# A change to a kernel

A Trainium2 kernel in Tile for eight cores. Each change is traced through the code before it is run; then its result is given, and at the end why.

## The inputs

From the reference program:

~~~python
kernel_name = 'mk_audio_tower_d2_tok_audfeat4096_r4_3700bc'
~~~

The reference program's inputs, by name, type and shape, before any split over the cores:

~~~text
x: bfloat16 [16, 64, 2048]
L0_tok_conv_in_w: bfloat16 [128, 64, 7]
L0_tok_dw_w: bfloat16 [128, 1, 5]
L0_tok_dw_b: bfloat16 [128]
L0_tok_pw_w: bfloat16 [128, 128, 1]
L0_tok_gn1_w: bfloat16 [128]
L0_tok_gn1_b: bfloat16 [128]
L0_tok_gn2_w: bfloat16 [128]
L0_tok_gn2_b: bfloat16 [128]
L0_attn_Wq: bfloat16 [4096, 1024]
L0_attn_Wk: bfloat16 [1024, 1024]
L0_attn_Wv: bfloat16 [1024, 1024]
L0_attn_Wo: bfloat16 [1024, 4096]
L0_ffn_route_w: bfloat16 [8, 1024]
L0_ffn_A: bfloat16 [8, 16, 1024]
L0_ffn_Bw: bfloat16 [8, 1024, 16]
L1_ffn_W: bfloat16 [1024, 1024]
L1_ffn_b: bfloat16 [1024]
L1_ffn_Wq: bfloat16 [256, 1024]
L1_ffn_Wk: bfloat16 [256, 1024]
L1_ffn_A: bfloat16 [8, 16, 1024]
L1_ffn_Bm: bfloat16 [8, 1024, 16]
~~~

## The kernel

This version passes the check below.

~~~python
import contextlib
import ml_dtypes
import numpy as np
import concourse.bass as bass
import concourse.tile as tile
from concourse import mybir
from concourse.libnrt import PhysicalAddress, get_dma_mask_from_physical, logical_to_physical_core_id
F32 = mybir.dt.float32
BF = mybir.dt.bfloat16
I32 = mybir.dt.int32
U32 = mybir.dt.uint32
ALU = mybir.AluOpType
ACT = mybir.ActivationFunctionType
AX = mybir.AxisListType
GROUPS = [list(range(8))]
ALL = ("core_a", "core_b", "hbm")
EPS = 1e-5
RSQRT_MAGIC = 520030195.48
RSQRT_C0 = (0.5 * 0.5 ** (1.0 / 3.0)) ** (1.0 / 3.0)
D = 1024
def input_shard_spec():
    return {
        "x": (ALL, None, None),
        "L0_attn_Wq": (ALL, None),
        "L0_attn_Wk": (ALL, None),
        "L0_attn_Wv": (ALL, None),
        "L0_attn_Wo": (None, ALL),
        "L0_ffn_A": (ALL, None, None),
        "L0_ffn_Bw": (None, ALL, None),
        "L1_ffn_W": (ALL, None),
        "L1_ffn_Wq": (ALL, None),
        "L1_ffn_Wk": (ALL, None),
        "L1_ffn_A": (ALL, None, None),
        "L1_ffn_Bm": (None, ALL, None),
    }
def _consts():
    bf = ml_dtypes.bfloat16
    t = np.arange(128, dtype=np.float64)
    inv = 1.0 / 500000.0 ** (np.arange(0, 128, 2, dtype=np.float64) / 128)
    ang = np.concatenate([inv, inv])[:, None] * t[None, :]
    cos, sin = np.cos(ang) * 128.0 ** -0.25, np.sin(ang) * 128.0 ** -0.25
    sgn = np.where(np.arange(128) < 64, 1.0, -1.0)[:, None]
    sq = np.concatenate([np.eye(128), cos, sin, sin * sgn], axis=1)
    n = np.arange(512)
    even, odd = np.arange(0, 512, 2), np.arange(1, 512, 2)
    cols = []
    for f in (even, odd):
        th = 2 * np.pi * ((n[:, None] * f[None, :]) % D) / D
        fc, fs = np.cos(th), np.sin(th)
        if f[0] == 0:
            fc[:, 0] = (-1.0) ** n
        cols += [fc, fs]
    fwd = np.concatenate(cols, axis=1).reshape(4, 128, D).transpose(1, 0, 2).reshape(128, 4 * D)
    lag = np.arange(1, 513)
    f = np.concatenate([even, odd])
    inv_c = np.cos(2 * np.pi * ((f[:, None] * lag[None, :]) % D) / D) * (2.0 / D)
    inv_c[0] = (-1.0) ** lag / D
    inv_c = inv_c.reshape(4, 128, 512).transpose(1, 0, 2).reshape(128, 2048)
    return sq.astype(bf), fwd.astype(bf), inv_c.astype(bf)
def kernel(tc, ins, outs):
    nc = tc.nc
    out = outs[0]
    sq_np, fwd_np, inv_np = _consts()
    sq_d = nc.inline_tensor(sq_np, name="c_sq")
    fwd_d = nc.inline_tensor(fwd_np, name="c_fwd")
    inv_d = nc.inline_tensor(inv_np, name="c_inv")
    zd = [nc.dram_tensor(f"zd{b}", [128 * 2048, 1], BF) for b in range(2)]
    with (
        tc.sbuf_pool(name="const", bufs=1) as cp,
        tc.sbuf_pool(name="big", bufs=1) as big,
        tc.sbuf_pool(name="src", bufs=1) as sp,
        tc.sbuf_pool(name="keep", bufs=1) as kp,
        tc.sbuf_pool(name="small", bufs=4) as sm,
        tc.psum_pool(name="ps", bufs=6) as pm,
        tc.psum_pool(name="pt", bufs=2) as pt,
    ):
        def psum():
            return pm.tile([128, 512], F32, name="m", tag="m")
        def psum_t():
            return pt.tile([128, 1024], BF, name="t", tag="t")
        def rsqrt_steps(z, v, neg_var=False):
            ve = sm.tile([128, 1], F32, name="ve")
            t = sm.tile([128, 1], F32, name="tt")
            if neg_var:
                nc.vector.tensor_scalar(ve[:], v, 0.0, EPS, ALU.min, ALU.subtract)
            else:
                nc.vector.tensor_scalar(ve[:], v, -1.0, EPS, ALU.mult, ALU.subtract)
            yield
            nc.vector.tensor_scalar(z[:].bitcast(I32), ve[:].bitcast(I32), -0.5, RSQRT_MAGIC, ALU.mult, ALU.add)
            yield
            c = RSQRT_C0
            for _ in range(2):
                nc.vector.scalar_tensor_tensor(t[:], z[:], ve[:], z[:], ALU.mult, ALU.mult)
                yield
                nc.vector.scalar_tensor_tensor(z[:], t[:], 3.0 * c * c, z[:], ALU.add, ALU.mult)
                yield
                c = 2.0 * c ** 3
        def rsqrt(v, neg_var=False):
            z = sm.tile([128, 1], F32, name="z")
            run(rsqrt_steps(z, v, neg_var))
            return z
        def stats(chunks):
            st = sm.tile([128, 4, 6], F32, name="st")
            for i, c in enumerate(chunks):
                nc.vector.bn_stats(st[:, i, :], c)
            mv = sm.tile([128, 2], F32, name="mv")
            nc.vector.bn_aggr(mv[:], st[:, : len(chunks), :].rearrange("p a b -> p (a b)"))
            return mv
        def run(*gens):
            live = list(gens)
            while live:
                live = [g for g in live if next(g, live) is not live]
        def transpose8(xn, dst3):
            for half in range(2):
                p = psum_t()
                for k in range(4):
                    c = half * 512 + k * 128
                    nc.tensor.transpose(p[:, k * 128:(k + 1) * 128], xn[:, c:c + 128], ident)
                copy = nc.scalar.copy if half else nc.vector.tensor_copy
                copy(dst3[:, half * 4:half * 4 + 4, :], p[:, 0:512].rearrange("p (k t) -> p k t", k=4))
        x2t = kp.tile([128, 2, 2056], BF, name="x2t", tag="x2")
        nc.vector.memset(x2t[:, :, 0:4], 0.0)
        nc.vector.memset(x2t[:, :, 2048:2056], 0.0)
        warm = cp.tile([1, 2], F32, name="warm")
        nc.vector.memset(warm[:], 0.0)
        wz = kp.tile([128, 512], BF, name="wz", tag="pe", bufs=3)
        nc.gpsimd.memset(wz[:], 0.0)
        csq = cp.tile([128, 512], BF, name="csq")
        nc.sync.dma_start(csq[:, 0:128], sq_d[:, 0:128])
        wc = kp.tile([128, 64, 7], BF, name="wc", tag="qb", bufs=2)
        nc.scalar.dma_start(wc[:], ins["L0_tok_conv_in_w"][:, :, :])
        nc.sync.dma_start(x2t[0:64, 0, 3:2051], ins["x"][0, :, :])
        nc.scalar.dma_start(x2t[64:128, 0, 2:2050], ins["x"][0, :, :])
        pw = kp.tile([128, 128], BF, name="pw")
        nc.scalar.dma_start(pw[:], ins["L0_tok_pw_w"][:, :, 0])
        kvraw = kp.tile([128, 2, 1024], BF, name="kvraw", tag="v")
        nc.sync.dma_start(kvraw[:, 0, :], ins["L0_attn_Wk"][:, :])
        nc.scalar.dma_start(kvraw[:, 1, :], ins["L0_attn_Wv"][:, :])
        nc.sync.dma_start(x2t[0:64, 1, 3:2051], ins["x"][1, :, :])
        nc.scalar.dma_start(x2t[64:128, 1, 2:2050], ins["x"][1, :, :])
        nc.sync.dma_start(csq[:, 128:512], sq_d[:, 128:512])
        ident = csq[:, 0:128]
        cosT = csq[:, 128:256]
        sinT = csq[:, 256:384]
        sinS = csq[:, 384:512]
        dww = cp.tile([128, 5], BF, name="dww")
        nc.gpsimd.dma_start(dww[:], ins["L0_tok_dw_w"][:, 0, :])
        prm = cp.tile([128, 5], BF, name="prm")
        for i, nm in enumerate(["dw_b", "gn1_w", "gn1_b", "gn2_w", "gn2_b"]):
            nc.gpsimd.dma_start(prm[:, i:i + 1], ins[f"L0_tok_{nm}"][:].rearrange("(p o) -> p o", o=1))
        oT0 = sp.tile([128, 8192 // 2], BF, name="oT0", tag="oT0")
        qraw = oT0[:].rearrange("p (a f) -> p a f", a=4)
        for i in range(2):
            nc.sync.dma_start(qraw[:, 2 * i:2 * i + 2, :], ins["L0_attn_Wq"][i * 256:(i + 1) * 256, :].rearrange("(a p) f -> p a f", p=128))
        bw_raw = kp.tile([128, 2, 8, 16], BF, name="bw_raw")
        for i, nm in enumerate(["L0_ffn_Bw", "L1_ffn_Bm"]):
            nc.scalar.dma_start(bw_raw[:, i, :, :], ins[nm].rearrange("e o r -> o e r"))
        wraw = kp.tile([128, 1024], BF, name="wraw", tag="xn", bufs=2)
        nc.sync.dma_start(wraw[:], ins["L1_ffn_W"][:, :])
        fraw = kp.tile([128, 1024], BF, name="fraw", tag="xn", bufs=2)
        nc.gpsimd.dma_start(fraw[0:32, :], ins["L1_ffn_Wq"][:, :])
        nc.gpsimd.dma_start(fraw[32:64, :], ins["L1_ffn_Wk"][:, :])
        nc.gpsimd.dma_start(fraw[64:80, :], ins["L1_ffn_A"][0, :, :])
        nc.gpsimd.dma_start(fraw[80:96, :], ins["L0_ffn_A"][0, :, :])
        rw_raw = kp.tile([64, 128], BF, name="rw_raw")
        nc.scalar.dma_start(rw_raw[:], ins["L0_ffn_route_w"].rearrange("e (k p) -> (e k) p", p=128))
        prf = cp.tile([128, 5], F32, name="prf")
        ones = cp.tile([128, 128], F32, name="ones")
        nc.vector.memset(ones[:], 1.0 / 128.0)
        iota8 = cp.tile([128, 8], F32, name="iota8")
        nc.gpsimd.iota(iota8[:], pattern=[[1, 8]], base=0, channel_multiplier=0, allow_small_or_imprecise_dtypes=True)
        rowoff = cp.tile([128, 2], F32, name="rowoff")
        nc.gpsimd.iota(rowoff[:], pattern=[[1022, 2]], base=1, channel_multiplier=2048, allow_small_or_imprecise_dtypes=True)
        nc.gpsimd.tensor_copy(prf[:], prm[:])
        mA = big.tile([128, 6, 8, 128], BF, name="mA", tag="O0")
        mKV = mA[:, 0:2]
        mQ = mA[:, 2:6]
        mO = sp.tile([128, 4, 1024], BF, name="mO", tag="mO")
        mL = sp.tile([128, 2048], BF, name="mL", tag="mL")
        def wtrans(dst, raw, evac=None):
            p = psum_t()
            for k in range(8):
                nc.tensor.transpose(p[:, k * 128:(k + 1) * 128], raw(k), ident)
            done = lambda evac: evac(dst, p[:].rearrange("p (k o) -> p k o", k=8))
            return done(evac) if evac else done
        def sends(items):
            with tc.collective(replica_groups=GROUPS, shared_outs=[d for d, _ in items], sems=len(items)) as cc:
                incs = [
                    cc.remote_dma_broadcast_einops(d, s, remote_sem=sem, repeat="R p f -> S p R f")
                    for (d, s), sem in zip(items, cc.sems)
                ]
                for (d, _), sem, inc in zip(items, cc.sems, incs):
                    cc.wait_inc(sem, inc, acquire=[d])
        eKV = big.tile([128, 8, 2048], BF, name="eKV", tag="KV")
        eQ = [big.tile([128, 8, 2048], BF, name=f"eQ{i}", tag=f"Q{i}") for i in range(2)]
        eO = [None, None]
        def group_affine(mv, gamma, beta, s, bb, bias=None, idle=0):
            if bias is not None:
                nc.vector.tensor_tensor(mv[:, 0:1], mv[:, 0:1], bias, ALU.add)
                yield
            nc.vector.scalar_tensor_tensor(mv[:, 1:2], mv[:, 0:1], mv[:, 0:1], mv[:, 1:2], ALU.mult, ALU.add)
            p = psum_t()[:].bitcast(F32)
            for _ in range(idle):
                nc.tensor.matmul(p[:, 256:512], wz[:, 0:128], wz[:, 0:256], start=True, stop=True)
            nc.tensor.matmul(p[:, 0:2], ones[:], mv[:], start=True, stop=True)
            yield
            tot = sm.tile([128, 2], F32, name="tot")
            nc.vector.tensor_copy(tot[:], p[:, 0:2])
            yield
            var = sm.tile([128, 1], F32, name="var")
            nc.vector.scalar_tensor_tensor(var[:], tot[:, 0:1], tot[:, 0:1], tot[:, 1:2], ALU.mult, ALU.subtract)
            shift = sm.tile([128, 1], F32, name="shift")
            if bias is not None:
                nc.vector.tensor_tensor(shift[:], bias, tot[:, 0:1], ALU.subtract)
            else:
                nc.vector.tensor_scalar(shift[:], tot[:, 0:1], -1.0, None, ALU.mult)
            yield
            r = sm.tile([128, 1], F32, name="z")
            steps = rsqrt_steps(r, var[:], neg_var=True)
            next(steps)
            nc.vector.tensor_tensor(shift[:], shift[:], gamma, ALU.mult)
            yield
            yield from steps
            nc.vector.tensor_tensor(s[:], r[:], gamma, ALU.mult)
            nc.vector.scalar_tensor_tensor(bb[:], shift[:], r[:], beta, ALU.mult, ALU.add)
        h = [None, None]
        def conv1_mm(b, c, p):
            for m in range(4):
                nc.tensor.matmul(p[:], wcT[:, m, :], x2t[:, b, c * 512 + 2 * m:c * 512 + 2 * m + 512], start=(m == 0), stop=(m == 3))
        def affine_tiles():
            return sm.tile([128, 1], F32, name="gs"), sm.tile([128, 1], F32, name="gb")
        def conv1_gn(mv, s, bb):
            return group_affine(mv, prf[:, 1:2], prf[:, 2:3], s, bb)
        def conv1_pad(b):
            g = kp.tile([128, 2, 1028], BF, name=f"g{b}", tag=f"g{b}")
            nc.vector.memset(g[:, :, 0:1], 0.0)
            nc.vector.memset(g[:, :, 1025:1028], 0.0)
            return g
        def conv1_act(g, pc, s, bb, cs):
            for c in cs:
                nc.scalar.activation(
                    g[:, :, 256 * c + 1:256 * c + 257], pc[c][:].rearrange("p (t r) -> p r t", r=2),
                    ACT.Gelu, bias=bb[:], scale=s[:])
        def conv2_mm(g, c, p):
            for k in range(5):
                o = c * 512 + k // 2
                nc.tensor.matmul(p[:], w2[:, k, :], g[:, k % 2, o:o + 512], start=(k == 0), stop=(k == 4))
        def warmup(n):
            p = psum_t()[:].bitcast(F32)
            for _ in range(n):
                nc.tensor.matmul(p[:], wz[:, 0:128], wz[:], start=True, stop=True)
        def bn(st, i, p):
            nc.vector.bn_stats(st[:, i, :], p[:])
        def bn_sum(st, n):
            mv = sm.tile([128, 2], F32, name="mv")
            nc.vector.bn_aggr(mv[:], st[:, 0:n, :].rearrange("p a b -> p (a b)"))
            return mv
        def conv2_gn(mv, s, bb, idle=0):
            return group_affine(mv, prf[:, 3:4], prf[:, 4:5], s, bb, cbias[:], idle)
        def conv2_act(b, pc, s, bb):
            h[b] = kp.tile([128, 1024], F32, name=f"h{b}", tag=f"h{b}")
            for c in range(2):
                nc.scalar.activation(h[b][:, c * 512:(c + 1) * 512], pc[c][:], ACT.Gelu, bias=bb[:], scale=s[:])
        def norm(b, xn):
            mv = stats([h[b][:, 0:512], h[b][:, 512:1024]])
            yield
            r = sm.tile([128, 1], F32, name="z")
            yield from rsqrt_steps(r, mv[:, 1:2])
            for c in range(2):
                cols = slice(c * 512, (c + 1) * 512)
                nc.vector.tensor_scalar(xn[:, cols], h[b][:, cols], mv[:, 0:1], r[:], ALU.subtract, ALU.mult)
        def qtrans(a, evac):
            wtrans(mQ[:, a], lambda k: qraw[:, a, k * 128:(k + 1) * 128], evac)
        def otrans(i, evac):
            wtrans(mO[:, i, :].rearrange("p (k o) -> p k o", k=8), lambda k: oraw[:, k, i * 128:(i + 1) * 128], evac)
        dve, act = nc.vector.tensor_copy, nc.scalar.copy
        PE_ORDER = {mybir.EngineType.PE}
        ORDERED = {mybir.EngineType.PE, mybir.EngineType.Activation, mybir.EngineType.DVE}
        kvv = eKV[:].rearrange("p r (a k d) -> p r a k d", a=2, k=8)
        def rope_parts(p):
            qb = kp.tile([128, 512], BF, name="qb", tag="qb", bufs=2)
            nc.scalar.copy(qb[:], p[:])
            qc = kp.tile([128, 512], BF, name="qc", bufs=4)
            qs = kp.tile([128, 512], BF, name="qs", bufs=4)
            q3 = qb[:].rearrange("p (a t) -> p a t", a=4)
            nc.vector.tensor_tensor(qc[:].rearrange("p (a t) -> p a t", a=4), q3, cosT.unsqueeze(1).to_broadcast([128, 4, 128]), ALU.mult)
            nc.vector.tensor_tensor(qs[:].rearrange("p (a t) -> p a t", a=4), q3, sinT.unsqueeze(1).to_broadcast([128, 4, 128]), ALU.mult)
            return qc, qs
        def kproj_mm(p, b, j, heads):
            for i in heads:
                for k in range(8):
                    nc.tensor.matmul(p[:, i * 128:(i + 1) * 128], kvv[:, 4 * j + i, 0, k, :], xnT[:, k, b * 128:(b + 1) * 128], start=(k == 0), stop=(k == 7))
        def kproj_out(p):
            kb = kp.tile([128, 4, 128], BF, name="kb", tag="qb", bufs=2)
            nc.scalar.copy(kb[:], p[:].rearrange("p (a t) -> p a t", a=4))
            return kb
        def kproj(b, j):
            p = psum()
            kproj_mm(p, b, j, range(4))
            return kproj_out(p)
        def krope(b, j, kb):
            kc = kp.tile([128, 4, 128], BF, name="kc", tag="qc", bufs=4)
            sw = kp.tile([128, 4, 128], BF, name="sw", tag="qs", bufs=4)
            nc.vector.tensor_tensor(kc[:], kb[:], cosT.unsqueeze(1).to_broadcast([128, 4, 128]), ALU.mult)
            lo, hi = slice(0, 64), slice(64, 128)
            for src, dst in ((lo, hi), (hi, lo)):
                nc.vector.tensor_tensor(sw[dst], kb[src], sinS[src].unsqueeze(1).to_broadcast([64, 4, 128]), ALU.mult)
            ks = (slice(4 * j, 4 * j + 4), slice(b * 128, (b + 1) * 128))
            nc.vector.tensor_tensor(kr[:, ks[0], ks[1]], kc[:], sw[:], ALU.add)
            nc.scalar.copy(krr[lo, ks[0], ks[1]], kr[hi, ks[0], ks[1]])
            nc.scalar.mul(krr[hi, ks[0], ks[1]], kr[lo, ks[0], ks[1]], -1.0)
        def vproj(b, j):
            p = psum()
            for k in range(8):
                nc.tensor.matmul(p[:].rearrange("p (r d) -> p r d", r=4), xnT[:, k, b * 128:(b + 1) * 128], kvv[:, 4 * j:4 * j + 4, 1, k, :], start=(k == 0), stop=(k == 7))
            nc.scalar.copy(v[:, b, 4 * j:4 * j + 4, :], p[:].rearrange("p (r d) -> p r d", r=4))
        def qproj(n):
            i, gq = divmod(n, 2)
            qv = eQ[i // 2][:].rearrange("p r (a k d) -> p r a k d", a=2, k=8)
            parts = []
            for gp in range(2):
                p = psum()
                for j in range(2):
                    for k in range(8):
                        nc.tensor.matmul(p[:, j * 256:(j + 1) * 256], qv[:, 4 * gq + 2 * gp + j, i % 2, k, :], xnT[:, k, :], start=(k == 0), stop=(k == 7))
                parts.append(rope_parts(p))
            return parts
        def scores(n, b, parts):
            gq = n % 2
            ps = psum()
            for j in range(4):
                qc, qs = parts[j // 2]
                sl = slice((j % 2) * 256 + b * 128, (j % 2) * 256 + b * 128 + 128)
                o = ps[:, j * 128:(j + 1) * 128]
                nc.tensor.matmul(o, qc[:, sl], kr[:, 4 * gq + j, b * 128:(b + 1) * 128], start=True, stop=False)
                nc.tensor.matmul(o, qs[:, sl], krr[:, 4 * gq + j, b * 128:(b + 1) * 128], start=False, stop=True)
            nm = sm.tile([128, 4], F32, name="nm")
            nc.vector.tensor_reduce(nm[:], ps[:].rearrange("p (j t) -> p j t", j=4), axis=AX.X, op=ALU.max, negate=True)
            pe = kp.tile([128, 4, 128], BF, name="pe", tag="pe", bufs=3)
            su = sm.tile([128, 4], F32, name="su")
            for j in range(4):
                nc.scalar.activation(pe[:, j, :], ps[:, j * 128:(j + 1) * 128], ACT.Exp, bias=nm[:, j:j + 1], accum_out=su[:, j:j + 1])
            nc.vector.reciprocal(su[:], su[:])
            for j in range(4):
                nc.vector.tensor_scalar(pe[:, j, :], pe[:, j, :], su[:, j:j + 1], None, ALU.mult)
            return pe
        def ptrans(pe):
            pp = psum_t()
            for j in range(4):
                nc.tensor.transpose(pp[:, j * 128:(j + 1) * 128], pe[:, j, :], ident)
            peT = kp.tile([128, 4, 128], BF, name="peT", bufs=2)
            nc.vector.tensor_copy(peT[:], pp[:, 0:512].rearrange("p (j t) -> p j t", j=4))
            return peT
        def av(n, b, peT):
            i, gq = divmod(n, 2)
            pv = psum()
            for j in range(4):
                nc.tensor.matmul(pv[:, j * 128:(j + 1) * 128], v[:, b, 4 * gq + j, :], peT[:, j, :], start=True, stop=True)
            nc.scalar.copy(oT[b][:, i, 4 * gq:4 * gq + 4, :], pv[:].rearrange("p (j t) -> p j t", j=4))
        with tc.manual_schedule(engines=ORDERED):
            nc.scalar.activation(warm[:, 1:2], warm[:, 0:1], ACT.Gelu)
            pwarm = psum()
            for _ in range(5):
                nc.tensor.matmul(pwarm[:], wz[:, 0:128], wz[:], start=True, stop=True)
            wcp = kp.tile([128, 4, 2, 64], BF, name="wcp", tag="pe", bufs=3)
            nc.vector.memset(wcp[:, 3, 1, :], 0.0)
            wcv = wc[:].rearrange("p c k -> p k c")
            nc.vector.tensor_copy(wcp[:, 0:3, :, :], wcv[:, 0:6, :].rearrange("p (m k) c -> p m k c", k=2))
            nc.vector.tensor_copy(wcp[:, 3, 0, :], wcv[:, 6, :])
            wcT = kp.tile([128, 4, 128], BF, name="wcT", tag="pe", bufs=3)
            pwt = psum_t()
            for m in range(4):
                nc.tensor.transpose(pwt[:, m * 128:(m + 1) * 128], wcp[:, m, :, :].rearrange("p k c -> p (k c)"), ident)
            nc.vector.tensor_copy(wcT[:], pwt[:, 0:512].rearrange("p (m o) -> p m o", m=4))
            st = [[sm.tile([128, 4, 6], F32, name="st") for _ in range(2)] for _ in range(2)]
            p0 = [psum() for _ in range(4)]
            p1 = [psum() for _ in range(2)]
            for c in range(4):
                conv1_mm(0, c, p0[c])
                bn(st[0][0], c, p0[c])
            wtrans(mKV[:, 0], lambda k: kvraw[:, 0, k * 128:(k + 1) * 128], act)
            s0 = affine_tiles()
            gn = conv1_gn(bn_sum(st[0][0], 4), *s0)
            next(gn)
            wtrans(mKV[:, 1], lambda k: kvraw[:, 1, k * 128:(k + 1) * 128], act)
            pwt = psum_t()
            nc.tensor.transpose(pwt[:, 0:128], pw[:], ident)
            pwT = kp.tile([128, 128], BF, name="pwT")
            act(pwT[:], pwt[:, 0:128])
            w2 = kp.tile([128, 5, 128], BF, name="w2")
            for k in range(5):
                nc.gpsimd.tensor_scalar(w2[:, k, :], pwT[:], dww[:, k:k + 1], 1.0, ALU.mult, ALU.mult)
            for c in range(2):
                conv1_mm(1, c, p1[c])
            pcb = psum_t()[:].bitcast(F32)
            nc.tensor.matmul(pcb[:, 0:1], pwT[:], prm[:, 0:1], start=True, stop=True)
            cbias = cp.tile([128, 1], F32, name="cbias")
            act(cbias[:], pcb[:, 0:1])
            run(gn)
            g0, g1 = conv1_pad(0), conv1_pad(1)
            conv1_act(g0, p0, *s0, range(4))
            qtrans(0, act)
            qtrans(1, act)
            for c in range(2):
                bn(st[1][0], c, p1[c])
            q0 = [psum() for _ in range(2)]
            p1 += [psum() for _ in range(2)]
            for c in range(2):
                conv2_mm(g0, c, q0[c])
                bn(st[0][1], c, q0[c])
            qtrans(2, act)
            t0 = affine_tiles()
            gn = conv2_gn(bn_sum(st[0][1], 2), *t0, idle=4)
            next(gn)
            next(gn)
            for c in (2, 3):
                conv1_mm(1, c, p1[c])
            oraw = kp.tile([128, 8, 512], BF, name="oraw", tag="x2")
            for j in range(2):
                nc.sync.dma_start(oraw[:, 4 * j:4 * j + 4, :], ins["L0_attn_Wo"][j * 512:(j + 1) * 512, :].rearrange("(c p) d -> p c d", p=128))
            run(gn)
            for c in (2, 3):
                bn(st[1][0], c, p1[c])
            conv2_act(0, q0, *t0)
            qtrans(3, act)
            sends([(eKV[:], mKV.rearrange("p a k d -> p (a k d)"))] + [
                (eQ[i][:], mQ[:, 2 * i:2 * i + 2].rearrange("p a k d -> p (a k d)")) for i in range(2)])
            warmup(4)
            s1 = affine_tiles()
            gn = conv1_gn(bn_sum(st[1][0], 4), *s1)
            wtrans(mL[:, 0:1024].rearrange("p (k o) -> p k o", k=8), lambda k: wraw[:, k * 128:(k + 1) * 128], act)
            xn0 = kp.tile([128, 1024], BF, name="xn", tag="xn", bufs=2)
            nrm = norm(0, xn0)
            next(gn)
            next(nrm)
            warmup(9)
            run(nrm, gn)
            conv1_act(g1, p1, *s1, (0,))
            xnT = kp.tile([128, 8, 256], BF, name="xnT", tag="xnT")
            transpose8(xn0[:], xnT[:, :, 0:128])
            conv1_act(g1, p1, *s1, (1, 2, 3))
            kr = kp.tile([128, 8, 256], BF, name="kr", tag="g0")
            krr = kp.tile([128, 8, 256], BF, name="krr", tag="g1")
            v = kp.tile([128, 2, 8, 128], BF, name="v", tag="v")
            pk = psum()
            kproj_mm(pk, 0, 0, (0, 1))
            q1 = [psum() for _ in range(2)]
            for c in range(2):
                conv2_mm(g1, c, q1[c])
                bn(st[1][1], c, q1[c])
            kproj_mm(pk, 0, 0, (2, 3))
            kk = kproj_out(pk)
            t1 = affine_tiles()
            gn = conv2_gn(bn_sum(st[1][1], 2), *t1)
            pwt = psum_t()
            for k in range(8):
                nc.tensor.transpose(pwt[:, k * 96:(k + 1) * 96], fraw[0:96, k * 128:(k + 1) * 128], ident[0:96, 0:96])
            next(gn)
            next(gn)
            act(mL[:, 1024:1792], pwt[:, 0:768])
            kk2 = kproj(0, 1)
            run(gn)
            vproj(0, 0)
            conv2_act(1, q1, *t1)
            otrans(0, act)
            vproj(0, 1)
            nc.scalar.activation(warm[:, 1:2], warm[:, 0:1], ACT.Exp)
            xn1 = kp.tile([128, 1024], BF, name="xn", tag="xn", bufs=2)
            run(norm(1, xn1))
            transpose8(xn1[:], xnT[:, :, 128:256])
            krope(0, 0, kk)
            krope(0, 1, kk2)
        with tc.manual_schedule(engines=PE_ORDER):
            k10 = kproj(1, 0)
            otrans(1, act)
            k11 = kproj(1, 1)
            krope(1, 0, k10)
            otrans(2, dve)
            otrans(3, act)
            krope(1, 1, k11)
            eO[0] = big.tile([128, 8, 2048], BF, name="eO0", tag="O0")
            sends([(eO[0][:], mO[:, 0:2].rearrange("p a d -> p (a d)"))])
            parts = qproj(0)
            pwt = psum_t()
            for i in range(2):
                nc.tensor.transpose(pwt[:, i * 128:(i + 1) * 128], bw_raw[:, i, :, :].rearrange("p e r -> p (e r)"), ident)
            nc.tensor.transpose(pwt[:, 256:320], rw_raw[:], ident[0:64, 0:64])
            act(mL[:, 1792:2048], pwt[:, 0:256])
            rT = cp.tile([128, 8, 8], BF, name="rT")
            act(rT[:], pwt[:, 256:320].rearrange("p (e k) -> p e k", e=8))
            for j in range(2):
                vproj(1, j)
            oT1 = kp.tile([128, 4, 8, 128], BF, name="oT1", tag="x2")
            oTa = sp.tile([128, 4, 8, 128], BF, name="oTa", tag="oT0")
            oT = [oTa, oT1]
            peT = None
            for n in range(8):
                pes = [scores(n, b, parts) for b in range(2)]
                if n < 7:
                    parts = qproj(n + 1)
                if peT:
                    av(n - 1, 0, peT[0])
                p0 = ptrans(pes[0])
                if peT:
                    av(n - 1, 1, peT[1])
                peT = [p0, ptrans(pes[1])]
            for b in range(2):
                av(7, b, peT[b])
        eO[1] = big.tile([128, 8, 2048], BF, name="eO1", tag="KV")
        sends([(eO[1][:], mO[:, 2:4].rearrange("p a d -> p (a d)"))])
        eL = big.tile([128, 8, 2048], BF, name="eL", tag="Q0")
        sends([(eL[:], mL[:])])
        tbl = big.tile([128, 16, 1024], BF, name="tbl", tag="Q1")
        brow = kp.tile([128, 1024], BF, name="brow", tag="xnT")
        nc.sync.dma_start(brow[:], ins["L1_ffn_b"][:].rearrange("(o d) -> o d", o=1).to_broadcast([128, 1024]))
        nc.sync.dma_start(tbl[:, 0:4, :], fwd_d[:, :].rearrange("p (k f) -> p k f", k=4))
        nc.sync.dma_start(tbl[:, 4:6, :], inv_d[:, :].rearrange("p (k f) -> p k f", k=2))
        itab = tbl[:, 4:6, :].rearrange("p a (j f) -> p (a j) f", j=2)
        lbf = tbl[:, 6, :].rearrange("p (a f) -> p a f", a=2)
        pats0 = tbl[:, 7:12, :]
        zrow = [tbl[:, 12 + b, :] for b in range(2)]
        junk = [tbl[:, 14 + b, :] for b in range(2)]
        lw = eL[:, :, 0:1024].rearrange("p r (k o) -> p r k o", k=8)
        lx = eL[:, :, 1024:1792].rearrange("p r (k o) -> p r k o", k=8)
        lb0 = eL[:, :, 1792:1920]
        lb1 = eL[:, :, 1920:2048]
        def oproj(b, acc):
            for c in range(2):
                p = psum()
                for i in range(4):
                    ov = eO[i // 2][:].rearrange("p r (a d) -> p r a d", a=2)
                    for g in range(8):
                        nc.tensor.matmul(p[:], oT[b][:, i, g, :], ov[:, g, i % 2, c * 512:(c + 1) * 512], start=(i == 0 and g == 0), stop=(i == 3 and g == 7))
                        if g % 4 == 3 and (i, g) != (3, 7):
                            yield 0.86, 0.0
                add_h(b, c, p, acc)
                yield 0.86, 0.0
        def add_h(b, c, p, acc):
            hs = h[b][:, c * 512:(c + 1) * 512]
            nc.vector.scalar_tensor_tensor(hs, p[:], 1.0, hs, ALU.mult, ALU.add, accum_out=acc[:, c:c + 1])
        def sums():
            return sm.tile([128, 2], F32, name="acc")
        def center(b, acc, xc):
            negm = sm.tile([128, 1], F32, name="negm")
            nc.vector.tensor_scalar(negm[:], acc[:, 0:1], acc[:, 1:2], -1.0 / D, ALU.add, ALU.mult)
            nc.vector.tensor_scalar(xc[:, 0:512], h[b][:, 0:512], negm[:], None, ALU.add)
            nc.scalar.activation(xc[:, 512:1024], h[b][:, 512:1024], ACT.Identity, bias=negm[:])
            return negm
        def square_sum(b, x, bias=0.0):
            ss = sm.tile([128, 1], F32, name="ss")
            nc.scalar.activation(junk[b], x, ACT.Square, bias=bias, accum_out=ss[:])
            return ss
        def inv_var(ss, scale=1.0):
            r2 = sm.tile([128, 1], F32, name="r2")
            nc.vector.tensor_scalar(r2[:], ss[:], 1.0 / (D * scale), EPS / scale, ALU.mult, ALU.add)
            nc.vector.reciprocal(r2[:], r2[:])
            return r2
        def inv_std(ss):
            ve = sm.tile([128, 1], F32, name="var")
            nc.vector.tensor_scalar(ve[:], ss[:], -1.0 / D, None, ALU.mult)
            return rsqrt(ve[:], neg_var=True)
        def experts_T(wh):
            hT = kp.tile([128, 128], BF, name="hT", tag="peT", bufs=2)
            p = psum_t()
            nc.tensor.transpose(p[:, 0:128], wh, ident)
            nc.vector.tensor_copy(hT[:], p[:, 0:128])
            return hT
        def late(b, acc):
            xc = kp.tile([128, 1024], BF, name="xc", tag="xn", bufs=2)
            negm = center(b, acc, xc)
            xt2 = kp.tile([128, 2, 8, 128], BF, name=f"xt{b}", tag=f"g{b}")
            xt, ab = xt2[:, 0], xt2[:, 1].rearrange("p (a k) t -> p a (k t)", a=2)
            for half in range(2):
                p = psum_t()
                for k in range(4):
                    c = half * 512 + k * 128
                    nc.tensor.transpose(p[:, k * 128:(k + 1) * 128], xc[:, c:c + 128], ident)
                cp_ = nc.scalar.copy if half else nc.vector.tensor_copy
                cp_(xt[:, half * 4:half * 4 + 4, :], p[:, 0:512].rearrange("p (k t) -> p k t", k=4))
            ss = square_sum(b, h[b][:], negm[:])
            yield 0.5, 1.2
            p = psum()
            for k in range(8):
                nc.tensor.matmul(p[:, 128:136], xt[:, k, :], rT[:, :, k], start=(k == 0), stop=(k == 7))
            for k in range(8):
                nc.tensor.matmul(p[:, 0:128].rearrange("p (r e) -> p r e", r=8), xt[:, k, :], lx[:, :, k, 80:96], start=(k == 0), stop=(k == 7))
            for i, op in enumerate((ALU.add, ALU.subtract)):
                nc.gpsimd.tensor_tensor(ab[:, i, :], xt[:, 0:4, :].rearrange("p k t -> p (k t)"), xt[:, 4:8, :].rearrange("p k t -> p (k t)"), op)
            r2 = inv_var(ss)
            m8 = sm.tile([128, 8], F32, name="m8")
            i8 = sm.tile([128, 8], U32, name="i8")
            nc.vector.max(m8[:], p[:, 128:136])
            nc.vector.max_index(i8[:], m8[:], p[:, 128:136])
            tw = sm.tile([128, 1], F32, name="tw")
            nc.vector.tensor_tensor(tw[:], m8[:, 0:1], r2[:], ALU.mult)
            hot = sm.tile([128, 8], F32, name="hot")
            nc.vector.tensor_tensor(hot[:], iota8[:], i8[:, 0:1].to_broadcast([128, 8]), ALU.is_equal)
            wh = kp.tile([128, 8, 16], BF, name="wh", tag="qc", bufs=4)
            nc.vector.scalar_tensor_tensor(wh[:], p[:, 0:128].rearrange("p (e r) -> p e r", e=8), tw[:], hot[:].unsqueeze(2).to_broadcast([128, 8, 16]), ALU.mult, ALU.mult)
            yield 1.3, 1.5
            hT = experts_T(wh[:].rearrange("p e r -> p (e r)"))
            yield 0.1, 0.4
            z = zrow[b]
            zrows = zd[b][:, :].rearrange("(p n) o -> p (n o)", p=128).rearrange("p (a f) -> p a f", a=2)
            def fold(i):
                p = psum()
                for k in range(4):
                    nc.tensor.matmul(p[:, k * 128:(k + 1) * 128], lbf[:, i, k * 128:(k + 1) * 128], hT[:], start=True, stop=True)
                nc.vector.tensor_tensor(ab[:, i, :], ab[:, i, :], p[:], ALU.add)
            fold(0)
            for c in range(2):
                cols = slice(c * 512, (c + 1) * 512)
                p = psum()
                nc.tensor.matmul(p[:], ident, xc[:, cols], start=True, stop=False)
                nc.tensor.matmul(p[:].rearrange("p (r o) -> p r o", r=4), hT[:], lb0[:, 4 * c:4 * c + 4, :], start=False, stop=True)
                nc.scalar.copy(z[:, cols], p[:])
                nc.scalar.dma_start(zrows[:, :, cols], z[:, cols].unsqueeze(1).to_broadcast([128, 2, 512]))
                if not c:
                    fold(1)
            p = psum()
            nc.tensor.matmul(p[:, 0:1], hT[:], lbm[:], start=True, stop=True)
            mean = cp.tile([128, 1], F32, name=f"mean{b}")
            nc.vector.tensor_tensor(mean[:], p[:, 0:1], negm[:], ALU.subtract)
            yield 1.6, 0.0
            pw2 = kp.tile([128, 512], BF, name="pw2", tag="qs", bufs=4)
            for i in range(2):
                p = psum()
                for j in range(4):
                    f0 = i * 512 + j * 128
                    for k in range(4):
                        nc.tensor.matmul(p[:, j * 128:(j + 1) * 128], tbl[:, k, f0:f0 + 128], ab[:, i, k * 128:(k + 1) * 128], start=(k == 0), stop=(k == 3))
                sq = sqt[:, b, i, :]
                nc.scalar.square(sq, p[:])
                nc.vector.tensor_tensor(pw2[:, i * 256:(i + 1) * 256], sq[:, 0:256], sq[:, 256:512], ALU.add)
                yield 1.05, 1.1 * i
            ss = square_sum(b, z)
            p = psum()
            for j in range(4):
                nc.tensor.matmul(p[:], pw2[:, j * 128:(j + 1) * 128], itab[:, j, :], start=(j == 0), stop=(j == 3))
            m8 = sm.tile([128, 8], F32, name="m8")
            i8 = sm.tile([128, 8], U32, name="i8")
            nc.vector.max(m8[:], p[:, 0:511])
            nc.vector.max_index(i8[:], m8[:], p[:, 0:511])
            io = sm.tile([128, 6], U32, name="io")
            iop = io[:].rearrange("p (k s) -> p k s", s=2)
            nc.vector.tensor_scalar(iop[:, 0:2, 0], i8[:, 0:2], rowoff[:, 0:1], None, ALU.add)
            nc.vector.tensor_scalar(iop[:, 0:2, 1], i8[:, 0:2], -1.0, rowoff[:, 1:2], ALU.mult, ALU.add)
            pat = pats[b]
            for k in range(4):
                nc.gpsimd.indirect_dma_start(pat[:, k, :], None, zd[b][:, :], bass.IndirectOffsetOnAxis(ap=io[:, k:k + 1], axis=0))
            far = sm.tile([128, 2], F32, name="far")
            nc.vector.tensor_scalar(far[:, 0:1], i8[:, 2:3], -1.0, 511.0, ALU.mult, ALU.add)
            nc.vector.tensor_copy(far[:, 1:2], p[:, 511:512])
            nc.vector.scalar_tensor_tensor(far[:, 0:1], far[:, 1:2], m8[:, 2:3], far[:, 0:1], ALU.is_gt, ALU.mult)
            nc.vector.tensor_scalar(io[:, 4:5], i8[:, 2:3], far[:, 0:1], rowoff[:, 0:1], ALU.add, ALU.add)
            nc.gpsimd.indirect_dma_start(pat[:, 4, :], None, zd[b][:, :], bass.IndirectOffsetOnAxis(ap=io[:, 4:5], axis=0))
            r2 = inv_var(ss)
            r = inv_std(ss)
            v = sm.tile([128, 6], F32, name="v6")
            nc.vector.tensor_copy(v[:, 0:1], ss[:])
            nc.vector.tensor_copy(v[:, 1:5].rearrange("p (k s) -> p k s", s=2), m8[:, 0:2].unsqueeze(2).to_broadcast([128, 2, 2]))
            nc.vector.tensor_tensor(v[:, 5:6], m8[:, 2:3], far[:, 1:2], ALU.max)
            nm = sm.tile([128, 1], F32, name="nm1")
            nc.vector.tensor_reduce(nm[:], v[:], axis=AX.X, op=ALU.max, negate=True)
            nc.vector.tensor_tensor(nm[:], nm[:], r2[:], ALU.mult)
            ew = sm.tile([128, 6], F32, name="ew")
            sw = sm.tile([128, 1], F32, name="sw")
            nc.scalar.activation(ew[:], v[:], ACT.Exp, bias=nm[:], scale=r2[:], accum_out=sw[:])
            nc.vector.reciprocal(sw[:], sw[:])
            nc.vector.tensor_tensor(sw[:], sw[:], r[:], ALU.mult)
            nc.vector.tensor_scalar(ew[:], ew[:], sw[:], None, ALU.mult)
            nc.vector.tensor_scalar(ew[:, 0:1], ew[:, 0:1], 1.0, None, ALU.add)
            dg = dgt[:, b]
            for k in range(6):
                nc.vector.tensor_scalar(dg[:, k, :], ident, ew[:, k:k + 1], None, ALU.mult)
            yield 1.1, 5.2
            pT = [psum() for _ in range(2)]
            for k in range(6):
                src = pat[:, k - 1, :] if k else z
                for d in range(8):
                    nc.tensor.matmul(pT[d // 4][:, (d % 4) * 128:(d % 4 + 1) * 128], src[:, d * 128:(d + 1) * 128], dg[:, k, :], start=(k == 0 and d % 4 == 0), stop=(k == 5), skip_group_check=True)
                if k < 5:
                    yield 0.53, 0.45 * (k > 0)
            for half in range(2):
                cp_ = nc.scalar.copy if half else nc.vector.tensor_copy
                cp_(xt[:, half * 4:half * 4 + 4, :], pT[half][:].rearrange("p (k t) -> p k t", k=4))
            yield 0.53, 0.8
            p = psum_t()
            for k in range(8):
                nc.tensor.transpose(p[:, k * 128:(k + 1) * 128], xt[:, k, :], ident)
            ss = square_sum(b, p[:])
            nc.vector.scalar_tensor_tensor(h[b][:], p[:], mean[:], brow[:], ALU.add, ALU.add)
            yield 0.53, 0.0
            p = psum()
            for k in range(8):
                nc.tensor.matmul(p[:].rearrange("p (r o) -> p r o", r=8), xt[:, k, :], lx[:, :, k, 0:64], start=(k == 0), stop=(k == 7))
                if k == 3:
                    yield 1.05, 0.0
            p3 = p[:].rearrange("p (r a o) -> p r a o", r=8, a=2)
            q = kp.tile([128, 8, 32], F32, name="q", tag="qb", bufs=2)
            nc.scalar.copy(q[:], p3[:, :, 0, :])
            nc.vector.tensor_tensor(q[:], q[:], p3[:, :, 1, :], ALU.mult)
            s = sm.tile([128, 8], F32, name="s8")
            nc.vector.tensor_reduce(s[:], q[:], axis=AX.X, op=ALU.add)
            nm = sm.tile([128, 1], F32, name="nm1")
            nc.vector.tensor_reduce(nm[:], s[:], axis=AX.X, op=ALU.max, negate=True)
            r2 = inv_var(ss, 1.0 / float(np.sqrt(32.0)))
            nc.vector.tensor_tensor(nm[:], nm[:], r2[:], ALU.mult)
            su = sm.tile([128, 1], F32, name="su1")
            nc.scalar.activation(s[:], s[:], ACT.Exp, bias=nm[:], scale=r2[:], accum_out=su[:])
            nc.vector.reciprocal(su[:], su[:])
            pa = psum()
            for k in range(8):
                nc.tensor.matmul(pa[:, 0:128].rearrange("p (r o) -> p r o", r=8), xt[:, k, :], lx[:, :, k, 64:80], start=(k == 0), stop=(k == 7))
            wh = kp.tile([128, 8, 16], BF, name="wh", tag="qc", bufs=4)
            nc.vector.scalar_tensor_tensor(wh[:], pa[:, 0:128].rearrange("p (e r) -> p e r", e=8), su[:], s[:].unsqueeze(2).to_broadcast([128, 8, 16]), ALU.mult, ALU.mult)
            r = inv_std(ss)
            yield 1.6, 0.0
            pw_ = [psum() for _ in range(2)]
            pv = [t[:].rearrange("p (r o) -> p r o", r=4) for t in pw_]
            def dense(c, ks):
                for k in ks:
                    nc.tensor.matmul(pv[c], xt[:, k, :], lw[:, 4 * c:4 * c + 4, k, :], start=(k == 0), stop=False)
            def finish(c):
                nc.tensor.matmul(pv[c], hT[:], lb1[:, 4 * c:4 * c + 4, :], start=False, stop=True)
                nc.vector.scalar_tensor_tensor(obt[:, b, c, :], pw_[c][:], r[:], h[b][:, c * 512:(c + 1) * 512], ALU.mult, ALU.add)
            dense(0, range(4))
            yield 1.05, 0.0
            dense(0, range(4, 8))
            yield 1.05, 0.0
            hT = experts_T(wh[:].rearrange("p e r -> p (e r)"))
            dense(1, range(2))
            finish(0)
            yield 0.9, 0.0
            dense(1, range(2, 4))
            yield 0.5, 0.0
            dense(1, range(4, 8))
            finish(1)
            yield 1.3, 0.0
        ov = out[:, :, :].rearrange("(r two) s d -> two s r d", two=2)
        def send_out(cc, b):
            for arm in tc.SwitchCoreId([mybir.EngineType.Pool, mybir.EngineType.SP], n=128):
                me = arm.logical % 8
                ids = [logical_to_physical_core_id(arm.logical - me + r, 0) for r in range(8)]
                masks = [get_dma_mask_from_physical(i, ids[0]) for i in ids]
                root = PhysicalAddress.from_phys(ids[0])
                if not me:
                    cc.wait_entry_barrier(synchronizes=[ogt[:]])
                for c in range(2):
                    cols = slice(c * 512, (c + 1) * 512)
                    if me:
                        cc.remote_dma(ogt[:, b, c, me, :], obt[:, b, c, :], remote_sem=cc.sems[2 * b + c], local_sem=None,
                                      pid=root.pnc, routing_id=root.rid, dma_engine_mask=masks[me])
                    else:
                        nc.sync.dma_start(ov[b][:, 0, cols], obt[:, b, c, :])
                        cc.wait_inc(cc.sems[2 * b + c], sum(bin(m).count("1") for m in masks[1:]), acquire=[ogt[:, b, c]])
                        nc.sync.dma_start(ov[b][:, 1:8, cols], ogt[:, b, c, 1:8])
        with contextlib.ExitStack() as stack:
            stack.enter_context(tc.manual_schedule(engines=PE_ORDER))
            acc = [sums() for _ in range(2)]
            for _ in oproj(0, acc[0]):
                pass
            sqt = sp.tile([128, 2, 2, 512], F32, name="sqt", tag="mO")
            dgt = sp.tile([128, 2, 7, 128], BF, name="dgt", tag="mL")
            obt = kp.tile([128, 2, 2, 512], BF, name="obt", tag="v")
            lbs = sm.tile([128, 1], F32, name="lbs")
            nc.vector.tensor_reduce(lbs[:], lb0, axis=AX.XY, op=ALU.add)
            lbm = cp.tile([128, 1], BF, name="lbm")
            nc.vector.tensor_scalar(lbm[:], lbs[:], 1.0 / D, None, ALU.mult)
            nc.vector.tensor_scalar(lb0, lb0, lbm[:], None, ALU.subtract)
            for i, op in enumerate((ALU.add, ALU.subtract)):
                nc.gpsimd.tensor_tensor(lbf[:, i, :].rearrange("p (r o) -> p r o", r=4), lb0[:, 0:4, :], lb0[:, 4:8, :], op)
            o1, l0, l1 = oproj(1, acc[1]), late(0, acc[0]), late(1, acc[1])
            now, live, pats, done_o = 0.0, {"l0": 2.2}, [pats0], False
            gens = {"l0": l0, "l1": l1}
            steps, ended = {"l0": 0, "l1": 0}, []
            while live or not done_o:
                ready = [k for k in ("l1", "l0") if k in live and live[k] <= now]
                if not ready and not done_o:
                    st = next(o1, None)
                    if st is None:
                        done_o = True
                        live["l1"] = now + 2.2
                        pats.append(big.tile([128, 5, 1024], BF, name="pats", tag="O0"))
                        ogt = big.tile([128, 2, 2, 8, 512], BF, name="ogt", tag="KV")
                        cc = stack.enter_context(tc.collective(replica_groups=GROUPS, shared_outs=[ogt[:]], sems=4))
                    else:
                        now += st[0]
                    continue
                k = ready[0] if ready else min(live, key=live.get)
                now = max(now, live[k])
                st = next(gens[k], None)
                if st is None:
                    del live[k]
                    ended.append(int(k[1]))
                else:
                    now += st[0]
                    live[k] = now + st[1]
                    steps[k] += 1
                if ended and (steps["l1"] > 6 or "l1" not in live):
                    for e in ended:
                        if not e:
                            seen = sm.tile([1, 2], BF, name="seen")
                            nc.sync.dma_start(seen[:], pats[1][0:1, 4, 0:2])
                        send_out(cc, e)
                    ended = []
~~~

## The check

Each version is built for the chip and then run in the instruction-level simulator with its race detector on. The run must end, and the outputs must be finite and agree with the reference within bounds. A version can fail by a data race, a semaphore race, a deadlock, NaN or inf, wrong values, a read of memory that it has not written, or a refusal by the build. The simulator fills memory that was never written with NaN and refuses most reads of bytes that still belong to an earlier tile. Tile gives a tile its slot at its first write; tiles of one tag take their slots in the order in which the code first writes them, while other ready work may be reordered; a deadlock over slots is found when the kernel is built. The race detector takes semaphore waits and drains, with what follows from them, as order. Queue order serves between TensorE's matmuls and transposes, except in the row-tile case below; on another engine it does not order a compute instruction's write after an earlier compute instruction's read, whatever the distance. It also counts as data races, when nothing orders them, two engines on one PSUM bank and 32-partition quadrant, reads included; two matmuls from different row tiles of one tiling mode into one bank and quadrant; and two Pool instructions in which different Q7 cores both read or both write the same 16 partitions, the cores being counted from each operand's start partition. A wait on an engine's compute instruction covers its earlier compute instructions. Most reads of SBUF or PSUM bytes last written under another tensor's name are refused, padding included.

## Change 1, to the kernel above

~~~diff
--- before.py
+++ after.py
@@ -110,13 +110,13 @@
             live = list(gens)
             while live:
                 live = [g for g in live if next(g, live) is not live]
-        def transpose8(xn, dst3):
+        def transpose8(xn, dst3, both=False):
             for half in range(2):
                 p = psum_t()
                 for k in range(4):
                     c = half * 512 + k * 128
                     nc.tensor.transpose(p[:, k * 128:(k + 1) * 128], xn[:, c:c + 128], ident)
-                copy = nc.scalar.copy if half else nc.vector.tensor_copy
+                copy = nc.scalar.copy if half and not both else nc.vector.tensor_copy
                 copy(dst3[:, half * 4:half * 4 + 4, :], p[:, 0:512].rearrange("p (k t) -> p k t", k=4))
         x2t = kp.tile([128, 2, 2056], BF, name="x2t", tag="x2")
         nc.vector.memset(x2t[:, :, 0:4], 0.0)
@@ -172,7 +172,8 @@
         rowoff = cp.tile([128, 2], F32, name="rowoff")
         nc.gpsimd.iota(rowoff[:], pattern=[[1022, 2]], base=1, channel_multiplier=2048, allow_small_or_imprecise_dtypes=True)
         nc.gpsimd.tensor_copy(prf[:], prm[:])
-        mA = big.tile([128, 6, 8, 128], BF, name="mA", tag="O0")
+        mA = big.tile([128, 10, 8, 128], BF, name="mA", tag="O0")
+        oraw = mA[:, 6:10].rearrange("p a k o -> p (a k o)").rearrange("p (c d) -> p c d", c=8)
         mKV = mA[:, 0:2]
         mQ = mA[:, 2:6]
         mO = sp.tile([128, 4, 1024], BF, name="mO", tag="mO")
@@ -392,17 +393,20 @@
                 nc.gpsimd.tensor_scalar(w2[:, k, :], pwT[:], dww[:, k:k + 1], 1.0, ALU.mult, ALU.mult)
             for c in range(2):
                 conv1_mm(1, c, p1[c])
+            run(gn)
+            g0, g1 = conv1_pad(0), conv1_pad(1)
+            conv1_act(g0, p0, *s0, range(4))
             pcb = psum_t()[:].bitcast(F32)
             nc.tensor.matmul(pcb[:, 0:1], pwT[:], prm[:, 0:1], start=True, stop=True)
             cbias = cp.tile([128, 1], F32, name="cbias")
             act(cbias[:], pcb[:, 0:1])
-            run(gn)
-            g0, g1 = conv1_pad(0), conv1_pad(1)
-            conv1_act(g0, p0, *s0, range(4))
             qtrans(0, act)
             qtrans(1, act)
             for c in range(2):
                 bn(st[1][0], c, p1[c])
+            nc.vector.memset(oraw[:, :, 0:1], 0.0)
+            for j in range(2):
+                nc.sync.dma_start(oraw[:, 4 * j:4 * j + 4, :], ins["L0_attn_Wo"][j * 512:(j + 1) * 512, :].rearrange("(c p) d -> p c d", p=128))
             q0 = [psum() for _ in range(2)]
             p1 += [psum() for _ in range(2)]
             for c in range(2):
@@ -415,16 +419,10 @@
             next(gn)
             for c in (2, 3):
                 conv1_mm(1, c, p1[c])
-            oraw = kp.tile([128, 8, 512], BF, name="oraw", tag="x2")
-            for j in range(2):
-                nc.sync.dma_start(oraw[:, 4 * j:4 * j + 4, :], ins["L0_attn_Wo"][j * 512:(j + 1) * 512, :].rearrange("(c p) d -> p c d", p=128))
             run(gn)
             for c in (2, 3):
                 bn(st[1][0], c, p1[c])
             conv2_act(0, q0, *t0)
-            qtrans(3, act)
-            sends([(eKV[:], mKV.rearrange("p a k d -> p (a k d)"))] + [
-                (eQ[i][:], mQ[:, 2 * i:2 * i + 2].rearrange("p a k d -> p (a k d)")) for i in range(2)])
             warmup(4)
             s1 = affine_tiles()
             gn = conv1_gn(bn_sum(st[1][0], 4), *s1)
@@ -437,13 +435,15 @@
             run(nrm, gn)
             conv1_act(g1, p1, *s1, (0,))
             xnT = kp.tile([128, 8, 256], BF, name="xnT", tag="xnT")
-            transpose8(xn0[:], xnT[:, :, 0:128])
+            transpose8(xn0[:], xnT[:, :, 0:128], both=True)
+            otrans(0, dve)
             conv1_act(g1, p1, *s1, (1, 2, 3))
             kr = kp.tile([128, 8, 256], BF, name="kr", tag="g0")
             krr = kp.tile([128, 8, 256], BF, name="krr", tag="g1")
             v = kp.tile([128, 2, 8, 128], BF, name="v", tag="v")
             pk = psum()
             kproj_mm(pk, 0, 0, (0, 1))
+            otrans(1, dve)
             q1 = [psum() for _ in range(2)]
             for c in range(2):
                 conv2_mm(g1, c, q1[c])
@@ -452,17 +452,20 @@
             kk = kproj_out(pk)
             t1 = affine_tiles()
             gn = conv2_gn(bn_sum(st[1][1], 2), *t1)
+            qtrans(3, act)
+            sends([(eKV[:], mKV.rearrange("p a k d -> p (a k d)"))] + [
+                (eQ[i][:], mQ[:, 2 * i:2 * i + 2].rearrange("p a k d -> p (a k d)")) for i in range(2)])
+            next(gn)
+            next(gn)
+            kk2 = kproj(0, 1)
+            run(gn)
+            conv2_act(1, q1, *t1)
             pwt = psum_t()
             for k in range(8):
                 nc.tensor.transpose(pwt[:, k * 96:(k + 1) * 96], fraw[0:96, k * 128:(k + 1) * 128], ident[0:96, 0:96])
-            next(gn)
-            next(gn)
+            vproj(0, 0)
+            otrans(2, act)
             act(mL[:, 1024:1792], pwt[:, 0:768])
-            kk2 = kproj(0, 1)
-            run(gn)
-            vproj(0, 0)
-            conv2_act(1, q1, *t1)
-            otrans(0, act)
             vproj(0, 1)
             nc.scalar.activation(warm[:, 1:2], warm[:, 0:1], ACT.Exp)
             xn1 = kp.tile([128, 1024], BF, name="xn", tag="xn", bufs=2)
@@ -472,10 +475,8 @@
             krope(0, 1, kk2)
         with tc.manual_schedule(engines=PE_ORDER):
             k10 = kproj(1, 0)
-            otrans(1, act)
             k11 = kproj(1, 1)
             krope(1, 0, k10)
-            otrans(2, dve)
             otrans(3, act)
             krope(1, 1, k11)
             eO[0] = big.tile([128, 8, 2048], BF, name="eO0", tag="O0")
~~~

### Trace

1. The hunks, in order.
 - `transpose8` gains `both`. With it set, both halves are copied out of PSUM by VectorE.
 - `mA` grows from `[128, 6, 8, 128]` to `[128, 10, 8, 128]` (tag `O0`). `oraw` becomes a view of planes 6 to 9.
 - `run(gn)`, `conv1_pad` and `conv1_act(g0, ...)` move ahead of the `pcb` matmul and `act(cbias[:], ...)`. A memset of `oraw[:, :, 0:1]` and the two `L0_attn_Wo` loads are placed after `bn(st[1][0], c, p1[c])`.
 - The old `oraw` tile (pool `kp`, tag `x2`) with its loads goes. `qtrans(3, act)` and the `sends([(eKV[:], ...)] + ...)` call are removed after `conv2_act(0, q0, *t0)`.
 - `transpose8(xn0[:], ..., both=True)`, then `otrans(0, dve)`; `otrans(1, dve)` follows the first `kproj_mm`.
 - `qtrans(3, act)` and `sends(...)` return after `gn = conv2_gn(bn_sum(st[1][1], 2), *t1)`. The `fraw` transposes, `vproj(0, 0)` and `otrans(2, act)` are reordered.
 - `otrans(1, act)` and `otrans(2, dve)` leave the second schedule block.

2. `transpose8`. The expression `nc.scalar.copy if half and not both else nc.vector.tensor_copy` gives VectorE for halves 0 and 1 when `both=True`. For `xn1`, `both` is False, so half 1 stays on ScalarE as before. VectorE may read PSUM of any dtype and write bf16 to SBUF, so the operands are legal. Each half takes a fresh `psum_t()` and is evacuated before a later tile of tag `t` needs its slot.

3. The larger `mA`. Per partition it holds 10 * 8 * 128 * 2 = 20480 bytes. Tag `O0` also holds `eO0`, 8 * 2048 * 2 = 32768 bytes, and `pats`, 5 * 1024 * 2 = 10240 bytes. A tag is sized to its largest tile, so the pool does not grow. Tag `x2` loses one tile of 8192 bytes but keeps `x2t` at 8224 bytes. No space problem arises.

4. Shape of the `oraw` view. Planes 6 to 9 hold 4 * 8 * 128 = 4096 contiguous elements, and `(c d)` with `c=8` gives d = 512, the shape that the old tile had. `otrans` reads `oraw[:, k, i * 128:(i + 1) * 128]` for k from 0 to 7: for i = 0 columns 0 to 127, for i = 3 columns 384 to 511. All are inside the view.

5. Who writes `oraw` before its reads? The memset covers column 0 of each of the 8 rows, and the two loads cover rows 0 to 3 and 4 to 7 in full. They stand in the code before `otrans(0, dve)`. The loads overwrite the memset bytes, a write after a write that Tile orders with a semaphore. The bytes belong to the name `mA` in both accesses, so no other name is involved. This closes.

6. When does slot `O0` pass from `mA` to `eO0`? Readers of `mA` are the `sends` of `mKV` and `mQ`, and `otrans(0..3)`. The last is `otrans(3, act)` in the second block, before `eO[0] = big.tile(...)` and its first write. The release waits on those readers, none of which needs `eO0`. This closes without a cycle.

7. The `pcb` move. `act(cbias[:], pcb[:, 0:1])` now follows four Gelu activations on ScalarE. `cbias` is first read by the `conv2_gn` built after `qtrans(2, act)`, later in the code. `p0` is freed by `conv1_act(g0, p0, ...)`, and the next `psum()` calls follow it. The two `psum_t` slots are used by `gn`, then `pcb`, each read out before a third is needed. This closes.

8. The moved `sends`: who writes `eKV`, and who reads it first? The only writer of `eKV` in the code is `cc.remote_dma_broadcast_einops(d, s, ...)` inside `sends`, with `cc.wait_inc(sem, inc, acquire=[d])` as the point at which the data is known to have arrived. `eKV` is made by `big.tile([128, 8, 2048], BF, name="eKV", tag="KV")` and is the first tile of tag `KV`; no memset touches it.
 Readers go through `kvv = eKV[:].rearrange("p r (a k d) -> p r a k d", a=2, k=8)`.

9. The order in the changed first block, traced line by line after `conv2_act(0, q0, *t0)`: `warmup(4)`, `conv1_gn`, `wtrans(mL...)`, `norm(0, xn0)`, `warmup(9)`, `conv1_act(g1, p1, *s1, (0,))`, `transpose8`, `otrans(0, dve)`, `conv1_act(... (1, 2, 3))`, then `pk = psum()` and `kproj_mm(pk, 0, 0, (0, 1))`.
 The first trip has i = 0, k = 0: the stationary operand is `kvv[:, 0, 0, 0, :]`, that is `eKV[:, 0, 0:128]`. The last trip of this call has i = 1, k = 7: `eKV[:, 1, 896:1024]`. Then come `otrans(1, dve)`, `conv2_mm(g1, ...)`, and `kproj_mm(pk, 0, 0, (2, 3))`, which reads `eKV[:, 2:4, 0:1024]`. `kk = kproj_out(pk)` copies the result out. Only after `gn = conv2_gn(bn_sum(st[1][1], 2), *t1)` does `sends([(eKV[:], ...` appear.

10. Can the scheduler put the broadcast first? Dependencies are tracked in trace order, so these 32 matmuls have no producer for `eKV`; the later remote write is at most a write after their read. The block is `tc.manual_schedule(engines=ORDERED)` with PE in it, so the matmuls keep their place ahead of `qtrans(3, act)` on TensorE. The `sends` also reads `mQ[:, 2:4]`, whose plane 3 comes from that `qtrans(3, act)`, so the eQ1 part of this core's broadcast cannot precede them either. Before the change `sends` stood ahead of `kproj_mm`, and its `wait_inc` on `eKV` was what the matmuls followed; that wait has now moved behind them.

11. What do the matmuls see? No instruction has written these bytes under any name, and the tile gets its slot only at its first write, which comes with the later `sends`. Whether the build or the simulator reports it, the access is a read of a tile not yet written. Were it allowed to run, the bytes would be NaN fill, and `kk` would carry NaN to `krope(0, 0, kk)` and the scores of heads 0 to 3 of each group.

12. Remaining places. `kproj(0, 1)`, `vproj(0, 0)` and `vproj(0, 1)` stand after `sends`, so they follow the acquire. `qproj(0)` reads `eQ[0]` in the second block, also after it. The `fraw` transposes fill one `psum_t`, `otrans(2, act)` the other, and `act(mL[:, 1024:1792], pwt[:, 0:768])` frees the first, so two slots suffice. `mO` rows 0 and 1 are written before `sends([(eO[0]...` and rows 2 and 3 before `eO[1]`.

13. Weighing. The one fault found is certain on every schedule: `kproj_mm(pk, 0, 0, (0, 1))` reads `eKV` ahead of the only instruction that ever writes it. NaN further on would be a consequence of the same read, and a cycle is less likely since no wait points from the matmuls to the broadcast. The forecast is a read of memory never written.

Verdict before the run: it reads memory that it has not written, or goes out of bounds (chance of passing: 3 in 100).

### Result

The version read memory that it had not written, or went out of bounds.

~~~text
concourse.bass_interp.WorkerFailure: Worker process crashed during simulation: 1 (exit code 1), 2 (exit code 1), 3 (exit code 1), 4 (exit code 1), 5 (exit code 1), 6 (exit code 1), 7 (exit code 1), 8 (exit code 1)
Worker 1 raised RuntimeError: Attempt to read data for sbuf tensor eKV_170 (id: 27) accessed memory that's uninitialized
(The other workers' errors are in this exception's `raised`, and on stderr.)
~~~

## Trying a fix

Steps 9 to 11 found this: the sbuf tensor eKV_170 (id 27), read uninitialized on worker 1, is `eKV`, which `kproj_mm(pk, 0, 0, (0, 1))` reads before its broadcast. The repair returns `qtrans(3, act)` and `sends` to follow `conv2_act(0, q0, *t0)`, ahead of every reader.

~~~diff
--- before.py
+++ after.py
@@ -424,4 +424,7 @@
                 bn(st[1][0], c, p1[c])
             conv2_act(0, q0, *t0)
+            qtrans(3, act)
+            sends([(eKV[:], mKV.rearrange("p a k d -> p (a k d)"))] + [
+                (eQ[i][:], mQ[:, 2 * i:2 * i + 2].rearrange("p a k d -> p (a k d)")) for i in range(2)])
             warmup(4)
             s1 = affine_tiles()
@@ -453,7 +456,4 @@
             t1 = affine_tiles()
             gn = conv2_gn(bn_sum(st[1][1], 2), *t1)
-            qtrans(3, act)
-            sends([(eKV[:], mKV.rearrange("p a k d -> p (a k d)"))] + [
-                (eQ[i][:], mQ[:, 2 * i:2 * i + 2].rearrange("p a k d -> p (a k d)")) for i in range(2)])
             next(gn)
             next(gn)
~~~

The broadcast and its acquire again precede both `kproj_mm` calls, and `mKV` and all four planes of `mQ` are written first. The early `oraw` loads touch planes 6 to 9 only, apart from the planes sent. Tag `t` still needs at most two live tiles, and `mA` is still released before `eO0` is written. The remaining risk is a fault in the moved transposes or the `oraw` view that the first message hid. Chance of passing: 88 in 100.

The patched version passed the check.

The pass confirms that the first `kproj_mm` calls again have a producer and that the rest of the change holds with it; no chip ran the patched version. It cures the fault. It gives up the later place of `qtrans(3, act)` and of the whole broadcast. By the code, both could also stand directly ahead of `pk = psum()`, or only the `eQ[1]` send could follow a late `qtrans(3, act)`.

## Why change 1 failed

The deciding rule is the meaning of `acquire=`: `cc.wait_inc`, as called here, holds no engine, and of the accesses of the buffer only this core's later ones wait for the count. Before the change, `sends` stood ahead of both `kproj_mm` calls in the code, which protected them.

A chip would be harmed too (not run): the code gives the matmuls nothing to wait on for `eKV`, so they would multiply stale bytes into `kk`.

The trace in hindsight. The forecast was right, and by the real cause. Steps 8 to 10 decided it. Step 7 is false in "The two `psum_t` slots are used by `gn`, then `pcb`, each read out before a third is needed": between those two, `wtrans(mKV[:, 1], ...)` and `pwt` also take tiles of tag `t`, and the copy of `gn`'s tile to `tot` stands in the code after the `pwt` transpose. This had no part in the failure, and the patched version passes with that order. Step 11 is false in "the scores of heads 0 to 3 of each group": `kk` goes to `krope(0, 0, kk)`, which fills `kr[:, 0:4, 0:128]` and the same part of `krr`, used only by `gq` = 0 and batch 0. Step 11's doubt, build or simulator, is settled: a simulator worker raised it.

To carry over. When a collective send is moved later, list every read of its destination buffer between the old place and the new one: `acquire=` orders only accesses written after the wait, so each such read loses its producer.
